# Four-layer network of token mixing, routed experts and dense FP8 layer

A Trainium2 kernel in raw Bass, and a series of changes to it. Each change is traced through the code, then its result is given.

The kernel is a sequence of stages, each a block in which the engines run their own loops and meet only through semaphores. In `fetch_stage` the Pool engine gathers K expert rows per token into `got[j]`, the Vector engine scales them by `w[j]` and sums them through `acc[j]` into `total[j]`, and the Tensor engine transposes into the PSUM tensors `ps`. The Vector engine then adds `ps` into `xT`, or, where `out_rows` is given, writes its sum with `total[j]` to `acc[j]`, which the Sync engine stores. The 16 token tiles run in pairs: tile `n = 2 * i + j` uses slot `j` in turn `i`, and `give` refills `picked[j]` and `w[j]` for the next turn. The semaphores `picks_ready`, `fetched[j]`, `step`, `staged_done`, `turned`, `added` and `stored[j]` carry the order between and within the engines.

## The inputs

The reference program's inputs, by name, type and shape:

~~~text
x: float32 [4, 512, 512]
fside_BxSxS_0: float32 [4, 512, 512]
cond_512: float32 [4, 128]
L0_cond_w: float32 [512]
L0_cond_u: float32 [512]
L0_ffn_gate_w: float32 [16, 512]
L0_ffn_gate_up_packed: int32 [16, 64, 768]
L0_ffn_gate_up_scales: float32 [16, 4, 768]
L0_ffn_down_packed: int32 [16, 48, 512]
L0_ffn_down_scales: float32 [16, 3, 512]
L0_ffn_shared_gate_up_packed: int32 [64, 768]
L0_ffn_shared_gate_up_scales: float32 [4, 768]
L0_ffn_shared_down_packed: int32 [48, 512]
L0_ffn_shared_down_scales: float32 [3, 512]
L1_cond_w: float32 [512]
L1_cond_u: float32 [512]
L1_ffn_gate_w: float32 [512, 64]
L1_ffn_gate_proj: float32 [64, 512, 192]
L1_ffn_up_proj: float32 [64, 512, 192]
L1_ffn_down_proj: float32 [64, 192, 512]
L2_cond_w: float32 [512]
L2_cond_u: float32 [512]
L2_ffn_w_gate: float32 [1408, 512]
L2_ffn_w_up: float32 [1408, 512]
L2_ffn_w_down: float32 [512, 1408]
L2_ffn_up_reorder_index: int32 [512]
L2_ffn_down_reorder_index: int32 [1408]
L3_cond_w: float32 [512]
L3_cond_u: float32 [512]
L3_ffn_router_w: float32 [64, 512]
L3_ffn_w1: float32 [64, 192, 512]
L3_ffn_v1: float32 [64, 192, 512]
L3_ffn_w2: float32 [64, 192, 512]
~~~

## The kernel

This version passes the check below. Parts that the changes do not touch are left out, as marked.

~~~python
import concourse.bass as bass
from concourse import mybir
from contextlib import ExitStack
FP32, BF16, INT32 = mybir.dt.float32, mybir.dt.bfloat16, mybir.dt.int32
FP8 = mybir.dt.float8e4
ALU = mybir.AluOpType
ACT = mybir.ActivationFunctionType
AX = mybir.AxisListType
P = 128
BATCH, SEQ, DIM = 4, 512, 512
TOKENS = BATCH * SEQ
CT = DIM // P
COND = 128
COLS = CT * TOKENS
TILES = COLS // SEQ
class Stage:
    def __init__(self, nc, name):
        self.nc, self.name, self.stack = nc, name, ExitStack()
        self.sems, self.waited = [], None
    def __enter__(self):
        self.stack.__enter__()
        return self
# ... lines 23 to 27 left out
    def sb(self, name, shape, dtype=FP32):
        return self.stack.enter_context(self.nc.sbuf_tensor(f"{self.name}_{name}", shape, dtype))
    def ps(self, name, shape, dtype=FP32):
        return self.stack.enter_context(self.nc.psum_tensor(f"{self.name}_{name}", shape, dtype))
    def sem(self, name):
        self.sems.append(self.nc.alloc_semaphore(f"{self.name}_{name}"))
        return self.sems[-1]
    def apart(self, eng, sem, value):
        if isinstance(value, int) and value <= 0:
            return
        if self.waited is None:
            self.waited = self.sem("waited")
        eng.wait_ge(sem, value)
        eng.sem_inc(self.waited, 1)
    def block(self):
        return self.stack.enter_context(self.nc.Block())
def after(eng, sem, value):
    if not isinstance(value, int) or value > 0:
        eng.wait_ge(sem, value)
def in_turns(eng, body, turns):
    body(0)
    with eng.Fori(1, turns) as i:
        body(i)
def in_pairs(eng, body, turns):
    in_turns(eng, lambda i: [body(i, j) for j in range(2)], turns)
LAYERS = 4
# ... lines 54 to 62 left out
        def _(sp):
            sp.dma_start(w[:, :, :], w_dram).then_inc(small_in, 16)
            sp.dma_start(u[:, :, :], u_dram).then_inc(small_in, 16)
            sp.dma_start(condT[:, :], cond_dram).then_inc(small_in, 16)
        @block.tensor
        def _(pe):
            pe.wait_ge(small_in, 48)
            pe.matmul(tf_ps[:, :], ones[:, :], condT[:, :], start=True, stop=True).then_inc(tf_sum, 1)
        @block.scalar
        def _(act):
            act.wait_ge(small_in, 48)
            act.activation(ew[:, :, :], w[:, :, :], ACT.Exp).then_inc(exps, 1)
            act.wait_ge(exps, 1)
            act.activation(dw[:, :, :], ew[:, :, :], ACT.Exp, scale=-1.0).then_inc(exps, 1)
            act.wait_ge(tf_sum, 1)
            act.activation(tf[:, :], tf_ps[:, :], ACT.Sigmoid).then_inc(exps, 1)
        @block.vector
        def _(dve):
            dve.wait_ge(exps, 3)
            dve.tensor_scalar(tfd[:, :], tf[:, :], 0.5, 0.5, ALU.mult, ALU.add)
            dve.tensor_scalar(tfs[:, :], tf[:, :], 0.2, 0.8, ALU.mult, ALU.add).then_inc(halves, 1)
            dve.wait_ge(halves, 1)
            per_b = lambda t: t[:, :].unsqueeze(1).broadcast_to([P, CT, BATCH])
            per_c = lambda t, n: t[:, n, :].unsqueeze(2).broadcast_to([P, CT, BATCH])
            grid = lambda t: t.rearrange("p (c b) -> p c b", b=BATCH)
            for n in range(LAYERS):
                dve.tensor_tensor(grid(decay[:, n, :]), per_c(dw, n), per_b(tfd), ALU.mult)
                dve.tensor_copy(grid(bonus[:, n, :]), per_c(u, n))
            dve.tensor_copy(grid(factor[:, :]), per_b(tfs))
def mix_stage(nc, name, xT, x_in, hT, f_dram, decay_of, bonus_of, factor_of, rounded, rounded_done):
    with Stage(nc, name) as s:
# ... lines 94 to 101 left out
        def _(sp):
            for j in range(2):
                sp.dma_start(f[:, j, :], f_dram[:, j * SEQ:(j + 1) * SEQ]).then_inc(f_in[j], 16)
            with sp.Fori(1, TILES // 2) as i:
                for j in range(2):
                    sp.wait_ge(h_done, 2 * i + (j - 1))
                    sp.dma_start(f[:, j, :], f_dram[:, bass.ds((2 * i + j) * SEQ, SEQ)]).then_inc(f_in[j], 16)
        @block.scalar
        def _(act):
            act.wait_ge(x_in, 16)
            with act.Fori(0, TILES) as n:
                tile = bass.ds(n * SEQ, SEQ)
                act.activation(hT[:, tile], xT[:, tile], ACT.Sigmoid).then_inc(sigmoids, 1)
            def tile_work(i, j):
                n = 2 * i + j
                after(act, h_done, n)
                act.wait_ge(clipped, 2 * n + 1)
                act.activation(ek[:, j, :], fm[:, j, :], ACT.Exp).then_inc(exps, 1)
                act.wait_ge(clipped, 2 * n + 2)
                act.activation(euk[:, j, :], um[:, j, :], ACT.Exp).then_inc(exps, 1)
            in_pairs(act, tile_work, TILES // 2)
        @block.gpsimd
        def _(pool):
            def tile_work(i, j):
                n = 2 * i + j
                for src, dst in rounded:
                    part = src.shape[0] // TILES
                    pool.dma_start(dst[bass.ds(n * part, part), :, :], src[bass.ds(n * part, part), :, :]).then_inc(rounded_done, 16)
                pool.wait_ge(exps, 2 * n + 1)
                pool.tensor_tensor(ekv[:, j, :], ek[:, j, :], f[:, j, :], ALU.mult).then_inc(products, 1)
                pool.wait_ge(exps, 2 * n + 2)
                pool.tensor_tensor(euv[:, j, :], euk[:, j, :], f[:, j, :], ALU.mult).then_inc(products, 1)
                pool.wait_ge(scans, 4 * n + 2)
                pool.tensor_tensor(nf[:, j, :], nf[:, j, :], nb[:, j, :], ALU.add).then_inc(pool_sums, 1)
                pool.wait_ge(pool_sums, 2 * n + 1)
                pool.wait_ge(products, 2 * n + 2)
                pool.tensor_tensor(num[:, j, :], nf[:, j, :], euv[:, j, :], ALU.add).then_inc(pool_sums, 1)
                pool.wait_ge(sums, 5 * n + 5)
                pool.wait_ge(sigmoids, TILES)
                tile = bass.ds(n * SEQ, SEQ)
                pool.tensor_tensor(hT[:, tile], hT[:, tile], tmp[:, j, :], ALU.mult).then_inc(h_done, 1)
            in_pairs(pool, tile_work, TILES // 2)
        @block.vector
        def _(dve):
            for j in range(2):
                dve.memset(nb[:, j, SEQ - 1:SEQ], 0.0)
                dve.memset(db[:, j, SEQ - 1:SEQ], 0.0)
            def tile_work(i, j):
                n = 2 * i + j
                decay = decay_of[:, bass.ds(n, 1)]
# ... lines 152 to 176 left out
NEG = -3.0e38
F8_INNER = 1408
F8_MAX = 448.0
FT = F8_INNER // P
TT = TOKENS // P
QUANT_STEPS = 9
EXPONENT = 0x7F800000
FIRST_BATCH = 8
# ... lines 185 to 203 left out
class Float8Weights:
    TURNS = FT
    def __init__(self, nc, keep, wg_dram, wu_dram, wd_dram, index_dram, row_scale_dram, out_scale_dram):
        self.nc, self.gate_up_dram, self.wd_dram, self.index_dram = nc, (wg_dram, wu_dram), wd_dram, index_dram
        self.row_scale_dram, self.out_scale_dram = row_scale_dram, out_scale_dram
        self.qwT = keep.sb("qwT", [P, CT, 2 * F8_INNER], BF16)
        self.qdT = keep.sb("qdT", [P, FT, DIM], BF16)
        self.row_scale, self.out_scale = keep.sb("row_scale", [P, 2 * F8_INNER]), keep.sb("out_scale", [P, DIM])
# ... lines 212 to 242 left out
    def gather(self, pool, i, j):
        self.s.apart(pool, self.picks_ready, 2 * i + j + 2)
        pool.indirect_dma_start(self.src[j][:, :], None, self.gate_up_dram[j],
                                bass.IndirectOffsetOnAxis(ap=self.picked[j][:, :], axis=0)).then_inc(self.src_in[j], 16)
    def turn(self, pe, i, j):
        m = 2 * i + j
# ... lines 249 to 267 left out
    def begin_vector(self, dve):
        dve.memset(self.index[:, FT:FT + 1], 0).then_inc(self.picks_ready, 1)
        dve.wait_ge(self.index_in, 16)
        for j in range(2):
            dve.tensor_copy(self.picked[j][:, :], self.index[:, 0:1]).then_inc(self.picks_ready, 1)
    def round(self, dve, i, j):
        m = 2 * i + j
        dve.wait_ge(self.src_in[j], 16 * (i + 1))
        quantize(self.s, dve, self.src[j][:, :], self.scale[:, bass.ds(i + j * FT, 1)], self.inv[:, :], self.inv20[:, :],
                 self.magic[:, 0:DIM], self.moved[:, 0:DIM], self.q[j][:, :], self.step, QUANT_STEPS * m,
                 lambda: after(dve, self.turned, m))
        dve.tensor_copy(self.picked[j][:, :], self.index[:, bass.ds(i + 1, 1)]).then_inc(self.picks_ready, 1)
    def round_down(self, dve, i):
        dve.wait_ge(self.d_in, 16 * (i + 1))
        quantize(self.s, dve, self.dsrc[:, :], self.scale_d[:, bass.ds(i, 1)], self.inv[:, :], self.inv20[:, :], self.magic[:, :],
                 self.moved[:, :], self.dq[:, :], self.d_step, QUANT_STEPS * i, lambda: after(dve, self.d_turned, i))
def float8_stage(nc, name, xT, hT, ident, ident_bf, weights):
    qwT, qdT, row_scale, out_scale = weights.qwT, weights.qdT, weights.row_scale, weights.out_scale
    with Stage(nc, name) as s:
        NB, NC = 4, F8_INNER // 4
# ... lines 288 to 312 left out
        def _(pool):
            h4 = hT[:, :].rearrange("p (k n) -> p k n", k=CT)
            def stage(i, j):
                after(pool, h_turned, i - 1)
                pool.tensor_copy(hs[j][:, :, :], h4[:, :, bass.ds(i * P, P)]).then_inc(hs_done, 1)
            def body(i, j, first, last):
                if first:
                    stage(0, 0)
                if not last:
                    stage(i + 1, 1 - j)
                after(pool, t_step, QUANT_STEPS * i)
                for b in range(NB):
                    n = NB * i + b
                    pool.wait_ge(u_scaled, n + 1)
                    pool.tensor_tensor(u[:, b, :], u[:, b, :], row_scale[:, F8_INNER + b * NC:F8_INNER + (b + 1) * NC], ALU.mult)\
                        .then_inc(u_whole, 1)
                    pool.wait_ge(u_whole, n + 1)
                    pool.wait_ge(sil_done, NB * i + b + 1)
                    pool.tensor_tensor(t[:, b * NC:(b + 1) * NC], sil[:, b, :], u[:, b, :], ALU.mult).then_inc(t_done, 1)
            tiles(pool, body)
# ... lines 333 to 417 left out
        def _(dve):
# ... lines 419 to 434 left out
            def add_x(i):
                dve.wait_ge(y_turned, i + 1)
                cols = x4[:, :, bass.ds(i * P, P)]
                dve.tensor_tensor(cols, cols, ps_yT[:, :, :], ALU.add).then_inc(x_done, 1)
            def body(i, j, first, last):
                if first:
# ... lines 441 to 455 left out
class Route:
    def __init__(self, routed, total, top, tile, capacity=None, seq_major=False):
        self.routed, self.total, self.top, self.tile, self.capacity, self.seq_major = routed, total, top, tile, capacity, seq_major
        self.picks = top + total - routed
# ... lines 460 to 463 left out
def token_cols(r, view, i):
    S = P // BATCH
# ... lines 466 to 469 left out
def route_stage(nc, name, r, hT, ident, ones, before, gw_dram, expert_dram, slot_of, weight_of, expert_row,
                fills, zeros):
    GT = SEQ // P
    E, R = r.total, r.routed
    width = max(R + (0 if r.top == 8 else 8 - r.top), 8)
    pad = width - R
    K = r.picks
    with Stage(nc, name) as s:
        gw = s.sb("gw", [P, CT, R])
        lgT, lg, rp = s.sb("lgT", [R, SEQ]), s.sb("lg", [P, GT, width]), s.sb("rp", [P, GT, width])
        m8, ex, wt = s.sb("m8", [P, GT, 8]), s.sb("ex", [P, GT, R]), s.sb("wt", [P, GT, R])
        total, rec, run, gsum = s.sb("total", [P, GT]), s.sb("rec", [P, GT]), s.sb("run", [P, E]), s.sb("gsum", [P, E])
        sel, weight, place = s.sb("sel", [P, TT, E]), s.sb("weight", [P, TT, E]), s.sb("place", [P, TT, E])
        counts, whole, tiles_of, zero_e = s.sb("counts", [P, E]), s.sb("whole", [P, E], INT32), s.sb("tiles_of", [P, E]), s.sb("zero_e", [P, E])
        ends, base, tile_id, hits = s.sb("ends", [P, E]), s.sb("base", [P, E]), s.sb("tile_id", [P, 2]), s.sb("hits", [P, E])
        expert_f, expert_i = s.sb("expert_f", [P, 2]), s.sb("expert_i", [P, 2], INT32)
        s8, hot = s.sb("s8", [P, TT, 8]), s.sb("hot", [P, GT, K, E])
        fits = s.sb("fits", [P, TT, E]) if r.capacity else None
        ps_lgT, ps_lg, ps_pos, ps_cnt = s.ps("ps_lgT", [R, SEQ]), s.ps("ps_lg", [P, GT, R]), s.ps("ps_pos", [P, GT, E]), s.ps("ps_cnt", [P, E])
        names = ("gw_in", "lgT_done", "lgT_kept", "lg_done", "step", "gap_done", "ex_done", "pos_done", "run_done", "counted",
                 "ids", "finish", "experts_out", "experts_in", "start", "filled")
        (gw_in, lgT_done, lgT_kept, lg_done, step, gap_done, ex_done, pos_done, run_done, counted, ids, finish, experts_out,
         experts_in, start, filled) = (s.sem(n) for n in names)
        sel_step = 1 + GT + (1 if r.top < 8 else 0) + GT + 1
        steps = sel_step + 7
        block = s.block()
        @block.sync
        def _(sp):
            sp.dma_start(gw[:, :, :], gw_dram).then_inc(gw_in, 16)
            for region in fills:
                rows, cols = region.shape
                parts = min(P, rows)
                sp.dma_start(region.rearrange("(p a) n -> p (a n)", p=parts),
                             zeros[:, :].bitcast(region.dtype)[0:parts, 0:rows * cols // parts]).then_inc(filled, 16)
            if not r.capacity:
                sp.wait_ge(counted, 2)
                sp.dma_start(expert_dram.rearrange("(c p) -> p c", p=P), expert_i[:, :], allow_slow_non_contiguous=True)\
                  .then_inc(experts_out, 16)
                sp.wait_ge(experts_out, 16)
                sp.dma_start(expert_row[:, :], expert_dram[0:r.tiles].unsqueeze(0)).then_inc(experts_in, 16)
                sp.wait_ge(experts_in, 16)
            sp.wait_ge(filled, 16 * len(fills))
        @block.gpsimd
        def _(pool):
            pool.iota(tile_id[:, :], [[P, 2]], base=0, channel_multiplier=1, allow_small_or_imprecise_dtypes=True).then_inc(ids, 1)
            if r.capacity:
                pool.iota(base[:, :], [[r.capacity, E]], base=0, channel_multiplier=0, allow_small_or_imprecise_dtypes=True)\
                    .then_inc(ids, 1)
        @block.tensor
        def _(pe):
# ... lines 520 to 528 left out
            def turn(g):
                s.apart(pe, lgT_kept, g + 1)
                for t in range(GT):
                    last = pe.transpose(ps_lg[:, t, :], lgT[:, t * P:(t + 1) * P], ident[0:R, 0:R])
                last.then_inc(lg_done, 1)
            def places(g):
                pe.wait_ge(step, steps * g + sel_step)
                for t in range(GT):
                    pe.matmul(ps_pos[:, t, :], before[:, :], sel[:, bass.ds(g * GT + t, 1), :].rearrange("p t e -> p (t e)"),
                              start=True, stop=False)
                    for e in range(t):
                        pe.matmul(ps_pos[:, t, :], ones[:, :], sel[:, bass.ds(g * GT + e, 1), :].rearrange("p t e -> p (t e)"),
                                  start=False, stop=False)
                    last = pe.matmul(ps_pos[:, t, :], ones[:, :], run[:, :], start=False, stop=True)
                last.then_inc(pos_done, 1)
            pe.wait_ge(gw_in, 16)
# ... lines 545 to 554 left out
        def _(act):
            with act.Fori(0, BATCH) as g:
                act.wait_ge(lgT_done, g + 1)
                act.activation(lgT[:, :], ps_lgT[:, :], ACT.Copy).then_inc(lgT_kept, 1)
                act.wait_ge(gap_done, g + 1)
                act.activation(ex[:, :, :], rp[:, :, 0:R], ACT.Exp).then_inc(ex_done, 1)
        @block.vector
        def _(dve):
# ... lines 563 to 569 left out
            with dve.Fori(0, BATCH) as g:
                n = 0
                tiles = bass.ds(g * GT, GT)
                def link(ins):
                    nonlocal n
                    n += 1
                    ins.then_inc(step, 1)
                    s.apart(dve, step, steps * g + n)
                dve.wait_ge(lg_done, g + 1)
                link(dve.tensor_copy(lg[:, :, 0:R], ps_lg[:, :, :]))
# ... lines 580 to 587 left out
                dve.tensor_tensor(rp[:, :, 0:R], lg[:, :, 0:R], m8[:, :, 0:1].broadcast_to([P, GT, R]), ALU.subtract)\
                   .then_inc(gap_done, 1)
                s.apart(dve, ex_done, g + 1)
                link(dve.tensor_tensor(wt[:, :, :], ex[:, :, :], sel[:, tiles, 0:R], ALU.mult))
                link(dve.tensor_reduce(total[:, :], wt[:, :, :], AX.X, ALU.add))
                link(dve.reciprocal(rec[:, :], total[:, :]))
                link(dve.tensor_tensor(weight[:, tiles, 0:R], wt[:, :, :], rec[:, :].unsqueeze(2).broadcast_to([P, GT, R]), ALU.mult))
                s.apart(dve, pos_done, g + 1)
                link(dve.tensor_copy(place[:, tiles, :], ps_pos[:, :, :]))
                link(dve.tensor_reduce(gsum[:, :], sel[:, tiles, :].rearrange("p t e -> p e t"), AX.X, ALU.add))
# ... lines 598 to 605 left out
            dve.wait_ge(ids, 2 if r.capacity else 1)
            over_e = lambda t: t[:, :].unsqueeze(1).broadcast_to([P, TT, E])
            if r.capacity:
                then(dve.tensor_scalar(fits[:, :, :], place[:, :, :], float(r.capacity), None, ALU.is_lt))
# ... lines 610 to 612 left out
            else:
                dve.wait_ge(run_done, 1)
                then(dve.tensor_scalar(counts[:, :], ps_cnt[:, :], float(r.tile - 1), None, ALU.add))
                then(dve.tensor_copy(whole[:, :], counts[:, :]))
                then(dve.tensor_scalar(whole[:, :], whole[:, :], r.tile.bit_length() - 1, None, ALU.logical_shift_right))
                then(dve.tensor_copy(tiles_of[:, :], whole[:, :]))
                then(dve.tensor_tensor_scan(ends[:, :], tiles_of[:, :], zero_e[:, :], 0.0, ALU.add, ALU.add))
                then(dve.tensor_tensor(base[:, :], ends[:, :], tiles_of[:, :], ALU.subtract))
                then(dve.tensor_scalar(base[:, :], base[:, :], float(r.tile), None, ALU.mult))
                for c in range(2):
                    then(dve.tensor_scalar(hits[:, :], ends[:, :], tile_id[:, c:c + 1], None, ALU.is_le))
# ... lines 624 to 628 left out
            then(dve.tensor_scalar(place[:, :, :], place[:, :, :], -1.0, None, ALU.add))
            for t in range(TT):
                dve.max(s8[:, t, :], place[:, t, :])
            then(dve.memset(hits[:, 0:1], 0.0))
            then(dve.tensor_copy(slot_of[:, :, :], s8[:, :, 0:K]))
            for g in range(BATCH):
                tiles = slice(g * GT, (g + 1) * GT)
                per_pick = lambda t: t[:, tiles, :].unsqueeze(2).broadcast_to([P, GT, K, E])
                then(dve.tensor_tensor(hot[:, :, :, :], per_pick(place), s8[:, tiles, 0:K].unsqueeze(3).broadcast_to([P, GT, K, E]),
                                       ALU.is_equal))
                then(dve.tensor_tensor(hot[:, :, :, :], hot[:, :, :, :], per_pick(weight), ALU.mult))
                then(dve.tensor_reduce(weight_of[:, tiles, :], hot[:, :, :, :], AX.X, ALU.add))
def send_turns(eng, tile_work, side, side_turn, turns=None):
    pairs = TT // 2
    if side is None:
        in_pairs(eng, tile_work, pairs)
        return
    def both(i, third):
        for j in range(2):
            tile_work(i, j)
            side_turn(i, j, False)
        if third:
            side_turn(i, None, True)
# ... lines 652 to 654 left out
    with eng.Fori(CT, pairs) as i:
        both(i, False)
    with eng.Fori(pairs, turns or side.TURNS) as i:
        for j in range(2):
            side_turn(i, j, False)
def send_stage(nc, name, r, dtype, hT, ident, slot_of, x_rows, beside=None):
    K = r.picks
    with Stage(nc, name) as s:
        staged, rows = [s.sb(f"staged{j}", [P, CT, P]) for j in range(2)], [s.sb(f"rows{j}", [P, DIM], dtype) for j in range(2)]
        picked = [s.sb(f"picked{j}", [P, K], INT32) for j in range(2)]
        ps = [s.ps(f"ps{j}", [P, DIM]) for j in range(2)]
        staged_done, turned, kept, row_kept = (
            s.sem(n) for n in ("staged_done", "turned", "kept", "row_kept"))
        sent = [s.sem(f"sent{j}") for j in range(2)]
        view = hT[:, :].rearrange("p (k n) -> p k n", k=CT)
        side = beside(s) if beside else None
# ... lines 671 to 673 left out
            def _(sp):
                side.sync(sp)
        @block.vector
        def _(dve):
            def tile_work(i, j):
                n = 2 * i + j
                after(dve, turned, n)
                for kt, cols in enumerate(token_cols(r, view, n)):
                    dst = staged[j][:, kt, :]
                    if r.seq_major:
                        dst = dst.rearrange("p (s b) -> p s b", b=BATCH)
                    last = dve.tensor_copy(dst, cols)
                last.then_inc(staged_done, 1)
                after(dve, sent[j], 16 * K * i)
                dve.tensor_copy(picked[j][:, :], slot_of[:, bass.ds(n, 1), :].rearrange("p t k -> p (t k)")).then_inc(kept, 1)
            if side:
                side.begin_vector(dve)
            send_turns(dve, tile_work, side, lambda i, j, down: side.round_down(dve, i) if down else side.round(dve, i, j))
        @block.tensor
        def _(pe):
            def tile_work(i, j):
                n = 2 * i + j
                pe.wait_ge(staged_done, n + 1)
                after(pe, row_kept, n)
                for kt in range(CT):
                    last = pe.transpose(ps[j][:, kt * P:(kt + 1) * P], staged[j][:, kt, :], ident[:, :])
                last.then_inc(turned, 1)
            send_turns(pe, tile_work, side, lambda i, j, down: side.turn_down(pe, i) if down else side.turn(pe, i, j))
        @block.scalar
        def _(act):
            def tile_work(i, j):
                act.wait_ge(turned, 2 * i + j + 1)
                after(act, sent[j], 16 * K * i)
                act.activation(rows[j][:, :], ps[j][:, :], ACT.Copy).then_inc(row_kept, 1)
            send_turns(act, tile_work, side, lambda i, j, down: side.keep_down(act, i) if down else side.keep(act, i, j))
        @block.gpsimd
        def _(pool):
            def tile_work(i, j):
                pool.wait_ge(row_kept, 2 * i + j + 1)
                s.apart(pool, kept, 2 * i + j + 1)
                for k in range(K):
                    off = bass.IndirectOffsetOnAxis(ap=picked[j][:, k:k + 1], axis=0)
                    if r.capacity:
                        pool.indirect_dma_start(x_rows, off, rows[j][:, :], None, bounds_check=r.slots - 1, oob_is_err=False)\
                            .then_inc(sent[j], 16)
                    else:
                        pool.indirect_dma_start(x_rows, off, rows[j][:, :], None).then_inc(sent[j], 16)
            if side:
                for j in range(2):
                    side.gather(pool, 0, j)
            send_turns(pool, tile_work, side, lambda i, j, down: None if down else side.gather(pool, i + 1, j),
                       side.TURNS - 1 if side else None)
            for j in range(2):
                pool.wait_ge(sent[j], 16 * K * TT // 2)
def fetch_stage(nc, name, r, dtype, out_dtype, xT, ident_out, slot_of, weight_of, y_rows, ident, out_rows=None):
    K = r.picks
    with Stage(nc, name) as s:
        picked, w = [s.sb(f"picked{j}", [P, K], INT32) for j in range(2)], [s.sb(f"w{j}", [P, K]) for j in range(2)]
        got = [s.sb(f"got{j}", [P, K, DIM], dtype) for j in range(2)]
        acc = [s.sb(f"acc{j}", [P, DIM]) for j in range(2)]
        total = [s.sb(f"total{j}", [P, DIM], out_dtype) for j in range(2)]
        staged = [s.sb(f"staged{j}", [P, CT, P]) for j in range(2)]
        ps = [s.ps(f"ps{j}", [P, CT, P], out_dtype) for j in range(2)]
        picks_ready, step, turned, added, staged_done = (s.sem(n) for n in ("picks_ready", "step", "turned", "added", "staged_done"))
        fetched, stored = [s.sem(f"fetched{j}") for j in range(2)], [s.sem(f"stored{j}") for j in range(2)]
        view = xT[:, :].rearrange("p (k n) -> p k n", k=CT)
        block = s.block()
        @block.gpsimd
        def _(pool):
            def tile_work(i, j):
                s.apart(pool, picks_ready, 2 * i + j + 1)
                for k in range(K):
                    pool.indirect_dma_start(got[j][:, k, :], None, y_rows,
                                            bass.IndirectOffsetOnAxis(ap=picked[j][:, k:k + 1], axis=0)).then_inc(fetched[j], 16)
            in_pairs(pool, tile_work, TT // 2)
        @block.tensor
        def _(pe):
            def tile_work(i, j):
                n = 2 * i + j
                if out_rows is None:
                    pe.wait_ge(step, K * (n + 1))
                    after(pe, added, n)
                    for kt in range(CT):
                        last = pe.transpose(ps[j][:, kt, :], total[j][:, kt * P:(kt + 1) * P], ident_out[:, :])
                else:
                    pe.wait_ge(staged_done, n + 1)
                    after(pe, added, n)
                    for kt in range(CT):
                        last = pe.transpose(ps[j][:, kt, :], staged[j][:, kt, :], ident[:, :])
                last.then_inc(turned, 1)
            in_pairs(pe, tile_work, TT // 2)
        @block.vector
        def _(dve):
            def give(i, j):
                n = 2 * i + j
                dve.tensor_copy(picked[j][:, :], slot_of[:, bass.ds(n, 1), :].rearrange("p t k -> p (t k)"))
                dve.tensor_copy(w[j][:, :], weight_of[:, bass.ds(n, 1), :].rearrange("p t k -> p (t k)")).then_inc(picks_ready, 1)
            def tile(i, j, more):
                n = 2 * i + j
                if out_rows is not None:
                    after(dve, turned, n)
                    for kt, cols in enumerate(token_cols(r, view, n)):
                        dst = staged[j][:, kt, :]
                        if r.seq_major:
                            dst = dst.rearrange("p (s b) -> p s b", b=BATCH)
                        last = dve.tensor_copy(dst, cols)
                    last.then_inc(staged_done, 1)
                    s.apart(dve, stored[j], 16 * i)
                dve.wait_ge(fetched[j], 16 * K * (i + 1))
                dve.tensor_scalar(acc[j][:, :], got[j][:, 0, :], w[j][:, 0:1], None, ALU.mult).then_inc(step, 1)
                for k in range(1, K):
                    dve.wait_ge(step, K * n + k)
                    dst = total[j] if k == K - 1 else acc[j]
                    dve.scalar_tensor_tensor(dst[:, :], got[j][:, k, :], w[j][:, k:k + 1], acc[j][:, :], ALU.mult, ALU.add)\
                       .then_inc(step, 1)
                dve.wait_ge(turned, n + 1)
                if out_rows is None:
                    cols = view[:, :, bass.ds(n * P, P)]
                    dve.tensor_tensor(cols, cols, ps[j][:, :, :], ALU.add).then_inc(added, 1)
                else:
                    dve.wait_ge(step, K * (n + 1))
                    dve.tensor_tensor(acc[j][:, :], total[j][:, :], ps[j][:, :, :].rearrange("p k n -> p (k n)"), ALU.add)\
                       .then_inc(added, 1)
                if more:
                    give(i + 1, j)
            for j in range(2):
                give(0, j)
            def tile_work(i, j):
                tile(i, j, True)
            in_pairs(dve, tile_work, TT // 2 - 1)
            for j in range(2):
                tile(TT // 2 - 1, j, False)
        @block.sync
        def _(sp):
            if out_rows is not None:
                def tile_work(i, j):
                    sp.wait_ge(added, 2 * i + j + 1)
                    sp.dma_start(out_rows[bass.ds((2 * i + j) * P, P), :], acc[j][:, :]).then_inc(stored[j], 16)
                in_pairs(sp, tile_work, TT // 2)
                for j in range(2):
                    sp.wait_ge(stored[j], 16 * (TT // 2))
RING = 4
class Tile:
    def __init__(self, q, j):
        self.q, self.j, self.n = q, j, RING * q + j
    def back(self, k):
        return Tile(self.q + (self.j - k) // RING, (self.j - k) % RING)
    def exists(self, tiles):
        return not isinstance(self.n, int) or 0 <= self.n < tiles
def ring_steps(eng, body, tiles, lag, beside=False, looped=None):
    def side_turn(turn):
        for h in range(2):
            for j in range(RING):
                body(Tile(2 * turn + h, j), turn, h)
    done = 2
    if beside:
        side_turn(0)
        with eng.Fori(1, TILES // 2 - 1) as turn:
            side_turn(turn)
        side_turn(TILES // 2 - 1)
        done = TILES
    else:
        for n in range(done * RING):
            body(Tile(n // RING, n % RING), None, None)
    rounds = min(tiles - 1, looped or tiles) // RING
    with eng.Fori(done, rounds) as q:
        for j in range(RING):
            body(Tile(q, j), None, None)
    for n in range(rounds * RING, tiles + lag):
        body(Tile(n // RING, n % RING), None, None)
def tiles_stage(nc, name, r, dtype, inner, ident, x_rows, y_rows, gu_dram, d_dram, expert_row=None,
                beside=None):
    T, n_t = r.tile, r.tiles
    IP = P if inner % P == 0 else 96
    IC = inner // IP
    low = dtype == BF16
    joined = 2 * inner <= SEQ
    with Stage(nc, name) as s:
        ring = lambda n, shape, d=dtype, count=RING: [s.sb(f"{n}{j}", shape, d) for j in range(count)]
        wgu, wd = ring("wgu", [P, CT, 2 * inner]), ring("wd", [IP, IC, DIM])
        xg, xgT = ring("xg", [T, DIM]), ring("xgT", [P, CT, T])
        sil, mid, midT, y = ring("sil", [T, inner]), ring("mid", [T, inner]), ring("midT", [IP, IC, T]), ring("y", [T, DIM])
        if low:
            gu, den = ring("gu", [T, 2 * inner]), s.sb("den", [T, inner], dtype)
        ps_x = s.ps("ps_x", [P, CT, T], dtype)
        ps_g = [s.ps(f"ps_g{j}", [T, SEQ]) for j in range(2)]
        ps_u = ps_g if joined else [s.ps(f"ps_u{j}", [T, SEQ]) for j in range(2)]
        u_at = inner if joined else 0
        ps_m, ps_y = s.ps("ps_m", [IP, IC, T], dtype), s.ps("ps_y", [T, DIM])
        gu_in, down_in, xg_in, y_out = ([s.sem(f"{n}{j}") for j in range(RING)] for n in ("gu_in", "down_in", "xg_in", "y_out"))
        names = ("x_turned", "x_kept", "gu_done", "gu_kept", "act_done", "mid_done", "m_turned", "m_kept", "y_done", "y_kept", "chain")
        x_turned, x_kept, gu_done, gu_kept, act_done, mid_done, m_turned, m_kept, y_done, y_kept, chain = (s.sem(n) for n in names)
        side = beside(s) if beside else None
        block = s.block()
# ... lines 868 to 876 left out
        def _(sp):
            if side:
                side.begin_sync(sp)
            def expert(t):
                return t.n if expert_row is None else sp.value_load(expert_row[0:1, bass.ds(t.n, 1)], min_val=0, max_val=r.total - 1)
            def step(t, turn, h):
                if t.exists(n_t):
# ... lines 884 to 899 left out
        def _(pool):
            def step(t, turn, h):
                d = t.back(3)
                if d.exists(n_t):
                    pool.wait_ge(y_kept, d.n + 1)
                    pool.dma_start(y_rows[bass.ds(d.n * T, T), :], y[d.j][:, :]).then_inc(y_out[d.j], 16)
                if turn is not None:
                    side.gpsimd(pool, turn, h, t.j)
            if side:
                side.begin_gpsimd(pool)
            ring_steps(pool, step, n_t, 3, beside=side is not None, looped=looped)
            for j in range(RING):
                pool.wait_ge(y_out[j], 16 * ((n_t + RING - 1 - j) // RING))
        @block.tensor
        def _(pe):
            def turn_x(t):
                s.apart(pe, x_kept, t.n)
                s.apart(pe, xg_in[t.j], 16 * (t.q + 1))
                for kt in range(CT):
                    last = pe.transpose(ps_x[:, kt, :], xg[t.j][:, kt * P:(kt + 1) * P], ident[0:T, 0:T])
                last.then_inc(x_turned, 1)
            def gate_up(t):
# ... lines 922 to 925 left out
                halves = ((ps_g, 0, 2 * inner),) if joined else ((ps_g, 0, inner), (ps_u, inner, 2 * inner))
                for ps, lo, hi in halves:
                    for kt in range(CT):
                        last = pe.matmul(ps[b][:, 0:hi - lo], xgT[t.j][:, kt, :], wgu[t.j][:, kt, lo:hi],
                                         start=kt == 0, stop=kt == CT - 1)
                last.then_inc(gu_done, 1)
            def turn_mid(t):
                s.apart(pe, mid_done, t.n + 1)
                s.apart(pe, m_kept, t.n)
                for c in range(IC):
                    last = pe.transpose(ps_m[:, c, :], mid[t.j][:, c * IP:(c + 1) * IP], ident[0:T, 0:T])
                last.then_inc(m_turned, 1)
            def down(t):
# ... lines 939 to 1026 left out
def unpack_stage(nc, name, experts, words_dram, scales_dram, out_dram):
    G = scales_dram.shape[0] // experts
    N = words_dram.shape[1]
    W = 16 * G
    PER = 16 * (1 + 2 * G)
    pairs = experts // 2
    with Stage(nc, name) as s:
        words, scales = [s.sb(f"words{j}", [P, N], INT32) for j in range(2)], [s.sb(f"scales{j}", [P, N]) for j in range(2)]
        out = [s.sb(f"out{j}", [P, 8, N]) for j in range(2)]
        mags, signs = ([[s.sb(f"{n}{j}{odd}", [P, N], INT32) for odd in range(2)] for j in range(2)] for n in ("mag", "sign"))
        mag_mask, sign_mask = s.sb("mag_mask", [P, 1], INT32), s.sb("sign_mask", [P, 1], INT32)
        loaded, stored = [s.sem(f"loaded{j}") for j in range(2)], [s.sem(f"stored{j}") for j in range(2)]
        masks, step, unpacked = s.sem("masks"), s.sem("step"), s.sem("unpacked")
        block = s.block()
        @block.sync
        def _(sp):
            def load(i, j, count=2):
                n = 2 * i + j
                sp.dma_start(words[j][0:count * W, :], words_dram[bass.ds(n * 2 * W, count * W), :]).then_inc(loaded[j], 16)
                for g in range(count * G):
                    sp.dma_start(scales[j][16 * g:16 * g + 16, :], scales_dram[bass.ds(n * 2 * G + g, 1), :].broadcast_to([16, N]))\
                      .then_inc(loaded[j], 16)
            for j in range(2):
                load(0, j)
            with sp.Fori(1, pairs // 2) as i:
                for j in range(2):
                    sp.wait_ge(unpacked, 2 * i + j - 1)
                    load(i, j)
            sp.wait_ge(unpacked, pairs - 1)
            load(pairs // 2, 0, count=1)
        @block.vector
        def _(dve):
# ... lines 1059 to 1061 left out
            def pair(i, j, count=2):
                n = 2 * i + j
                rows, mag, sign = count * W, mags[j], signs[j]
                w = words[j][0:rows, :]
                masked = lambda m: m[0:rows, :].broadcast_to([rows, N])
                dve.wait_ge(loaded[j], PER * i + 16 * (1 + count * G))
                dve.scalar_tensor_tensor(mag[0][0:rows, :], w, 2, masked(mag_mask), ALU.logical_shift_left, ALU.bitwise_and)
# ... lines 1069 to 1090 left out
        def _(act):
            def store(i, j, count=2):
                n = 2 * i + j
                act.wait_ge(unpacked, n + 1)
                for e in range(count):
                    dst = out_dram[bass.ds(2 * n + e, 1), :, :].rearrange("e (a r) (k n) -> k r (e a) n", r=16, k=G)
                    for k in range(G):
                        rows = slice(16 * (G * e + k), 16 * (G * e + k + 1))
                        act.dma_start(dst[k], out[j][rows, :, :]).then_inc(stored[j], 16)
            def tile_work(i, j):
                store(i, j)
            in_pairs(act, tile_work, pairs // 2)
            store(pairs // 2, 0, count=1)
            act.wait_ge(stored[0], 16 * G * (pairs + 1))
            act.wait_ge(stored[1], 16 * G * pairs)
class Ratios:
    LATER = LAYERS - 1
    def __init__(self, s, space, f_dram, decay, bonus, factor, ratio_dram):
# ... lines 1109 to 1117 left out
        self.f_in, self.stored = [s.sem(f"f_in{j}") for j in range(2)], [s.sem(f"stored{j}") for j in range(self.LATER)]
    def load(self, sp, c, h, first=False):
        if not first:
            sp.wait_ge(self.sums, 5 * self.LATER * (c - 1))
# ... lines 1122 to 1187 left out
    def store(self, act, c, l):
        act.wait_ge(self.ratio_done, self.LATER * c + l + 1)
        act.dma_start(self.ratio_dram[l][:, bass.ds(c * SEQ, SEQ)], self.out[l]).then_inc(self.stored[l], 16)
    def end_scalar(self, act):
        self.store(act, TILES - 1, self.LATER - 1)
        for l in range(self.LATER):
            act.wait_ge(self.stored[l], 16 * TILES)
    def begin_gpsimd(self, pool):
        pool.wait_ge(self.ek_done, 1)
        pool.tensor_tensor(self.ekv[0], self.ek[0], self.f[0], ALU.mult).then_inc(self.ekv_done, 1)
    def gpsimd(self, pool, turn, h, j):
        c = 2 * turn + h
        if j < self.LATER:
            m = self.LATER * c + j
            m2 = (self.LATER * h + j) % 2
            add = lambda a, b: pool.tensor_tensor(a, a, b, ALU.add).then_inc(self.sums, 1)
            pool.wait_ge(self.eu_done, m + 1)
            if not (isinstance(m, int) and m == 0):
# ... lines 1206 to 1216 left out
def apply_stage(nc, name, xT, hT, ratio_dram):
    N, PART = 4, COLS // 4
# ... lines 1219 to 1223 left out
        def _(sp):
            for k in range(N):
                sp.dma_start(ratio[k][:, :], ratio_dram[:, k * PART:(k + 1) * PART]).then_inc(ratio_in[k], 16)
        @block.scalar
        def _(act):
            for k in range(N):
                part = slice(k * PART, (k + 1) * PART)
                act.activation(hT[:, part], xT[:, part], ACT.Sigmoid).then_inc(sigmoids, 1)
        @block.vector
        def _(dve):
            for k in range(N):
                part = slice(k * PART, (k + 1) * PART)
                dve.wait_ge(ratio_in[k], 16)
                dve.wait_ge(sigmoids, k + 1)
                dve.tensor_tensor(hT[:, part], hT[:, part], ratio[k][:, :], ALU.mult)
ZEROS = 4096
def program(nc, x, f, cond, mix_w, mix_u, l0_router, l0_gate_up, l0_gate_up_scales, l0_down, l0_down_scales,
            l1_router, l1_gate_up, l1_down, l2_gate, l2_up, l2_down, l2_index, l3_router, l3_gate_up, l3_down,
            identity, earlier, out_rows):
    def scratch(name, shape, dtype=FP32):
        return nc.dram_tensor(name, shape, dtype, kind="Internal").ap()
# ... lines 1245 to 1249 left out
    with Stage(nc, "all") as a:
# ... lines 1251 to 1255 left out
        with Stage(nc, "start") as s:
            block = s.block()
            @block.sync
            def _(sp):
                for dst, src in ((ident, identity), (before, earlier)):
                    sp.dma_start(dst[:, :], src).then_inc(constants_in, 16)
                sp.dma_start(xT[:, :], x).then_inc(x_in, 16)
                sp.wait_ge(constants_in, 32)
            @block.vector
            def _(dve):
                dve.memset(ones[:, :], 1.0)
                dve.memset(zeros[:, :], 0.0)
                dve.wait_ge(constants_in, 32)
                dve.tensor_copy(ident_bf[:, :], ident[:, :])
        def sparse(layer, r, dtype, inner, router, gate_up, down, out=None, beside=None, beside_send=None):
            ident_in = ident_bf if dtype == BF16 else ident
            x_rows, y_rows = (scratch(f"l{layer}_{n}_rows", [r.rows, DIM], dtype) for n in ("x", "y"))
# ... lines 1273 to 1296 left out
            def _(pool):
                pool.wait_ge(weights_rounded, 2 * 16 * TILES)
# ... lines 1299 to 1313 left out
def _columns(w):
    return _by_nibble(w, 0).reshape(CT, P).T
def _router(w):
    return _by_nibble(w, 0).reshape(CT, P, -1).transpose(1, 0, 2)
def kernel(**inputs):
# ... lines 1319 to 1348 left out
    for name, a in arrays.items():
        arrays[name] = np.ascontiguousarray(a)
        args[name] = nc.dram_tensor(f"in_{name}", a.shape, mybir.dt.from_np(a.dtype), kind="ExternalInput").ap()
    out = nc.dram_tensor("out_rows", [TOKENS, DIM], FP32, kind="ExternalOutput").ap()
# ... lines 1353 to 1358 left out
~~~

## The check

Each version is built for the chip and then run in the instruction-level simulator with its race detector on. The run must end, and the outputs must be finite and agree with the reference within bounds. A version can fail by a data race (a PSUM bank conflict among them), a semaphore race, a deadlock, NaN or inf, wrong values, a read of memory that it has not written, or a refusal by the build. The simulator fills memory that was never written with NaN and refuses most reads of bytes that still belong to an earlier tile.

## Change 1, to the kernel above

This one passes the check and is taken as given; some later changes start from it.

~~~diff
--- before.py
+++ after.py
@@ -726,16 +726,16 @@
             for j in range(2):
                 pool.wait_ge(sent[j], 16 * K * TT // 2)
 def fetch_stage(nc, name, r, dtype, out_dtype, xT, ident_out, slot_of, weight_of, y_rows, ident, out_rows=None):
-    K = r.picks
+    K, B = r.picks, 4
     with Stage(nc, name) as s:
-        picked, w = [s.sb(f"picked{j}", [P, K], INT32) for j in range(2)], [s.sb(f"w{j}", [P, K]) for j in range(2)]
-        got = [s.sb(f"got{j}", [P, K, DIM], dtype) for j in range(2)]
-        acc = [s.sb(f"acc{j}", [P, DIM]) for j in range(2)]
-        total = [s.sb(f"total{j}", [P, DIM], out_dtype) for j in range(2)]
-        staged = [s.sb(f"staged{j}", [P, CT, P]) for j in range(2)]
+        picked, w = [s.sb(f"picked{j}", [P, K], INT32) for j in range(B)], [s.sb(f"w{j}", [P, K]) for j in range(B)]
+        got = [s.sb(f"got{j}", [P, K, DIM], dtype) for j in range(B)]
+        acc = [s.sb(f"acc{j}", [P, DIM]) for j in range(B)]
+        total = [s.sb(f"total{j}", [P, DIM], out_dtype) for j in range(B)]
+        staged = [s.sb(f"staged{j}", [P, CT, P]) for j in range(B)]
         ps = [s.ps(f"ps{j}", [P, CT, P], out_dtype) for j in range(2)]
         picks_ready, step, turned, added, staged_done = (s.sem(n) for n in ("picks_ready", "step", "turned", "added", "staged_done"))
-        fetched, stored = [s.sem(f"fetched{j}") for j in range(2)], [s.sem(f"stored{j}") for j in range(2)]
+        fetched, stored = [s.sem(f"fetched{j}") for j in range(B)], [s.sem(f"stored{j}") for j in range(B)]
         view = xT[:, :].rearrange("p (k n) -> p k n", k=CT)
         block = s.block()
         @block.gpsimd
~~~

## Change 2, on top of change 1

~~~diff
--- before.py
+++ after.py
@@ -741,27 +741,27 @@
         @block.gpsimd
         def _(pool):
             def tile_work(i, j):
-                s.apart(pool, picks_ready, 2 * i + j + 1)
+                s.apart(pool, picks_ready, B * i + j + 1)
                 for k in range(K):
                     pool.indirect_dma_start(got[j][:, k, :], None, y_rows,
                                             bass.IndirectOffsetOnAxis(ap=picked[j][:, k:k + 1], axis=0)).then_inc(fetched[j], 16)
-            in_pairs(pool, tile_work, TT // 2)
+            in_turns(pool, lambda i: [tile_work(i, j) for j in range(B)], TT // B)
         @block.tensor
         def _(pe):
             def tile_work(i, j):
-                n = 2 * i + j
+                n = B * i + j
                 if out_rows is None:
                     pe.wait_ge(step, K * (n + 1))
                     after(pe, added, n)
                     for kt in range(CT):
-                        last = pe.transpose(ps[j][:, kt, :], total[j][:, kt * P:(kt + 1) * P], ident_out[:, :])
+                        last = pe.transpose(ps[j % 2][:, kt, :], total[j][:, kt * P:(kt + 1) * P], ident_out[:, :])
                 else:
                     pe.wait_ge(staged_done, n + 1)
                     after(pe, added, n)
                     for kt in range(CT):
-                        last = pe.transpose(ps[j][:, kt, :], staged[j][:, kt, :], ident[:, :])
+                        last = pe.transpose(ps[j % 2][:, kt, :], staged[j][:, kt, :], ident[:, :])
                 last.then_inc(turned, 1)
-            in_pairs(pe, tile_work, TT // 2)
+            in_turns(pe, lambda i: [tile_work(i, j) for j in range(B)], TT // B)
         @block.vector
         def _(dve):
             def give(i, j):
@@ -789,29 +789,29 @@
                 dve.wait_ge(turned, n + 1)
                 if out_rows is None:
                     cols = view[:, :, bass.ds(n * P, P)]
-                    dve.tensor_tensor(cols, cols, ps[j][:, :, :], ALU.add).then_inc(added, 1)
+                    dve.tensor_tensor(cols, cols, ps[j % 2][:, :, :], ALU.add).then_inc(added, 1)
                 else:
                     dve.wait_ge(step, K * (n + 1))
-                    dve.tensor_tensor(acc[j][:, :], total[j][:, :], ps[j][:, :, :].rearrange("p k n -> p (k n)"), ALU.add)\
+                    dve.tensor_tensor(acc[j][:, :], total[j][:, :], ps[j % 2][:, :, :].rearrange("p k n -> p (k n)"), ALU.add)\
                        .then_inc(added, 1)
                 if more:
                     give(i + 1, j)
-            for j in range(2):
+            for j in range(B):
                 give(0, j)
             def tile_work(i, j):
                 tile(i, j, True)
-            in_pairs(dve, tile_work, TT // 2 - 1)
-            for j in range(2):
-                tile(TT // 2 - 1, j, False)
+            in_turns(dve, lambda i: [tile_work(i, j) for j in range(B)], TT // B - 1)
+            for j in range(B):
+                tile(TT // B - 1, j, False)
         @block.sync
         def _(sp):
             if out_rows is not None:
                 def tile_work(i, j):
-                    sp.wait_ge(added, 2 * i + j + 1)
-                    sp.dma_start(out_rows[bass.ds((2 * i + j) * P, P), :], acc[j][:, :]).then_inc(stored[j], 16)
-                in_pairs(sp, tile_work, TT // 2)
-                for j in range(2):
-                    sp.wait_ge(stored[j], 16 * (TT // 2))
+                    sp.wait_ge(added, B * i + j + 1)
+                    sp.dma_start(out_rows[bass.ds((B * i + j) * P, P), :], acc[j][:, :]).then_inc(stored[j], 16)
+                in_turns(sp, lambda i: [tile_work(i, j) for j in range(B)], TT // B)
+                for j in range(B):
+                    sp.wait_ge(stored[j], 16 * (TT // B))
 RING = 4
 class Tile:
     def __init__(self, q, j):
~~~

The change moves the loops of `fetch_stage` to turns of `B` tiles, numbers tiles `B * i + j` on the Pool, Tensor and Sync engines, and indexes `ps` with `j % 2`. Two things are to be checked: whether `n` in `give` names the token tile whose rows the gather's turn fetches, and whether `n` in `tile` makes the waits on `turned` and `step` match the tile being processed.

`give(i + 1, j)` closes `tile(i, j, True)`, so at the end of turn 0 it reads `slot_of` at `n = 2 * 1 + j`, tiles 2 to 5. The Pool and Tensor engines number turn 1 as tiles 4 to 7. The largest `n` on the Vector engine is 2 * 3 + 3 = 9, so tiles 10 to 15 are never added. This fault shows only when outputs are compared, and an ordering fault is met before that.

Each tile adds K to `step`. In turn 0 `n` equals `j`, the waits match, and the turn leaves `step` at 4K. In turn 1, slot 0, the `tensor_scalar` writes `acc[0]` and raises `step` to 4K + 1. With `n = 2`, `dve.wait_ge(step, K * n + k)` at k = 1 asks for 2K + 1, which turn 0 has already passed.

The `scalar_tensor_tensor` therefore reads `acc[0]` with nothing holding it behind that write. The Trainium skill's page "VectorE: DVE Perf Modes" says issue order alone does not make such a same-engine read safe, so this is a data race on `acc[0]`.

Verdict: it fails with a data race.

Result: the version failed with a data race.

~~~text
RaceCondition: Single-core race (core 0)
READ(fetch0_acc0) without proper synchronization with prior op WRITE(fetch0_acc0) which is DVE instruction #1186, but this READ is only synchronized with DVE instructions through #1182.
Prior Instruction I-6701 : DVE TensorScalarPtr wait:S[fetch0_fetched0]>=R[DVE_tmp_6698] out=[dt.float32@fetch0_acc0_set:[[512, 128], [1, 512]]] in=[dt.float32@fetch0_got0_set:[[2560, 128], [1, 512]], dt.float32@fetch0_w0_set:[[5, 128], [1, 1]]] op0=AluOpType.mult reverse0=False op1=AluOpType.bypass reverse1=False apply_transpose=False is_tensor_scalar_addr=False is_scalar_tensor_tensor=False is_tensor_tensor_scan=False negate_second_output=False  update:S[fetch0_step]++1
[cut]
~~~

## Change 3, on top of change 1

~~~diff
--- before.py
+++ after.py
@@ -741,35 +741,35 @@
         @block.gpsimd
         def _(pool):
             def tile_work(i, j):
-                s.apart(pool, picks_ready, 2 * i + j + 1)
+                s.apart(pool, picks_ready, B * i + j + 1)
                 for k in range(K):
                     pool.indirect_dma_start(got[j][:, k, :], None, y_rows,
                                             bass.IndirectOffsetOnAxis(ap=picked[j][:, k:k + 1], axis=0)).then_inc(fetched[j], 16)
-            in_pairs(pool, tile_work, TT // 2)
+            in_turns(pool, lambda i: [tile_work(i, j) for j in range(B)], TT // B)
         @block.tensor
         def _(pe):
             def tile_work(i, j):
-                n = 2 * i + j
+                n = B * i + j
                 if out_rows is None:
                     pe.wait_ge(step, K * (n + 1))
                     after(pe, added, n)
                     for kt in range(CT):
-                        last = pe.transpose(ps[j][:, kt, :], total[j][:, kt * P:(kt + 1) * P], ident_out[:, :])
+                        last = pe.transpose(ps[j % 2][:, kt, :], total[j][:, kt * P:(kt + 1) * P], ident_out[:, :])
                 else:
                     pe.wait_ge(staged_done, n + 1)
                     after(pe, added, n)
                     for kt in range(CT):
-                        last = pe.transpose(ps[j][:, kt, :], staged[j][:, kt, :], ident[:, :])
+                        last = pe.transpose(ps[j % 2][:, kt, :], staged[j][:, kt, :], ident[:, :])
                 last.then_inc(turned, 1)
-            in_pairs(pe, tile_work, TT // 2)
+            in_turns(pe, lambda i: [tile_work(i, j) for j in range(B)], TT // B)
         @block.vector
         def _(dve):
             def give(i, j):
-                n = 2 * i + j
+                n = B * i + j
                 dve.tensor_copy(picked[j][:, :], slot_of[:, bass.ds(n, 1), :].rearrange("p t k -> p (t k)"))
                 dve.tensor_copy(w[j][:, :], weight_of[:, bass.ds(n, 1), :].rearrange("p t k -> p (t k)")).then_inc(picks_ready, 1)
             def tile(i, j, more):
-                n = 2 * i + j
+                n = B * i + j
                 if out_rows is not None:
                     after(dve, turned, n)
                     for kt, cols in enumerate(token_cols(r, view, n)):
@@ -789,29 +789,29 @@
                 dve.wait_ge(turned, n + 1)
                 if out_rows is None:
                     cols = view[:, :, bass.ds(n * P, P)]
-                    dve.tensor_tensor(cols, cols, ps[j][:, :, :], ALU.add).then_inc(added, 1)
+                    dve.tensor_tensor(cols, cols, ps[j % 2][:, :, :], ALU.add).then_inc(added, 1)
                 else:
                     dve.wait_ge(step, K * (n + 1))
-                    dve.tensor_tensor(acc[j][:, :], total[j][:, :], ps[j][:, :, :].rearrange("p k n -> p (k n)"), ALU.add)\
+                    dve.tensor_tensor(acc[j][:, :], total[j][:, :], ps[j % 2][:, :, :].rearrange("p k n -> p (k n)"), ALU.add)\
                        .then_inc(added, 1)
                 if more:
                     give(i + 1, j)
-            for j in range(2):
+            for j in range(B):
                 give(0, j)
             def tile_work(i, j):
                 tile(i, j, True)
-            in_pairs(dve, tile_work, TT // 2 - 1)
-            for j in range(2):
-                tile(TT // 2 - 1, j, False)
+            in_turns(dve, lambda i: [tile_work(i, j) for j in range(B)], TT // B - 1)
+            for j in range(B):
+                tile(TT // B - 1, j, False)
         @block.sync
         def _(sp):
             if out_rows is not None:
                 def tile_work(i, j):
-                    sp.wait_ge(added, 2 * i + j + 1)
-                    sp.dma_start(out_rows[bass.ds((2 * i + j) * P, P), :], acc[j][:, :]).then_inc(stored[j], 16)
-                in_pairs(sp, tile_work, TT // 2)
-                for j in range(2):
-                    sp.wait_ge(stored[j], 16 * (TT // 2))
+                    sp.wait_ge(added, B * i + j + 1)
+                    sp.dma_start(out_rows[bass.ds((B * i + j) * P, P), :], acc[j][:, :]).then_inc(stored[j], 16)
+                in_turns(sp, lambda i: [tile_work(i, j) for j in range(B)], TT // B)
+                for j in range(B):
+                    sp.wait_ge(stored[j], 16 * (TT // B))
 RING = 4
 class Tile:
     def __init__(self, q, j):
~~~

The change moves all loops of `fetch_stage` to turns of `B` tiles, numbers tiles `B * i + j` on every engine, and indexes `ps` with `j % 2`. Two things are to be checked: whether the wait on `added` keeps a transpose from overwriting a `ps[j % 2]` still to be read, and whether `give` rewrites `picked[j]` and `w[j]` only after their last readers have finished.

Tile `n = B * i + j` writes `ps[j % 2]`, and since `B` is even, the previous user of that tensor is tile n - 2. The add of tile n waits for `turned` at n + 1, so `added` cannot pass n before tile n is transposed. `after(pe, added, n)` thus means that tiles 0 to n - 1 have been added, the read for n - 2 among them. In the other direction, `turned` rises on the last transpose, and matmuls finish in program order by the Trainium skill's page "TensorE: Matmul & The Clock Gate". Both directions are ordered.

`give(i + 1, j)` ends `tile(i, j, True)`. That tile waited for `fetched[j]` at 16K(i + 1), the full count of every gather issued for slot `j`, so `picked[j]` is free. It also waited for `turned` at n + 1, behind the Tensor engine's wait for `step` at K(n + 1), or for `step` itself with `out_rows`; the reads of `w[j]` and `got[j]` are done.

The gives number 4 + 3 * 4 = 16, and the last gather waits for 4 * 3 + 3 + 1 = 16, so every wait on `picks_ready` is met.

Verdict: it passes the check.

Result: the version passed the check.

## Change 4, on top of change 3

~~~diff
--- before.py
+++ after.py
@@ -741,7 +741,7 @@
         @block.gpsimd
         def _(pool):
             def tile_work(i, j):
-                s.apart(pool, picks_ready, B * i + j + 1)
+                s.apart(pool, picks_ready, 2 * i + j + 1)
                 for k in range(K):
                     pool.indirect_dma_start(got[j][:, k, :], None, y_rows,
                                             bass.IndirectOffsetOnAxis(ap=picked[j][:, k:k + 1], axis=0)).then_inc(fetched[j], 16)
~~~

The change makes the Pool engine's wait on `picks_ready` in `fetch_stage` use `2 * i + j + 1` instead of `B * i + j + 1`, with turns still of `B` tiles. Two things are to be checked: whether that count implies `give` has written `picked[j]` for turn `i`, and whether it implies the Vector engine has finished reading `got[j]` before the next gather writes it.

The Vector engine first runs `give(0, j)` for four slots, which brings `picks_ready` to 4. `give(1, 0)`, at the end of tile 0, makes it 5. In turn 1, slot 0, the Pool engine now asks for 2 * 1 + 0 + 1 = 3. In turn 0 it already waited for 4 at slot 3, so this wait holds nothing back. The gather can read `picked[0]` while it still holds the slots of tile 0, and tile 4 would then be built from tile 0's rows.

The same count was the only line that kept a gather off a buffer still in use, because the Pool engine never waits on `step` or `turned`. Tile 0's `tensor_scalar` reads `got[0][:, 0, :]` after the four initial gives and before `give(1, 0)`. The turn 1 gather with k = 0 writes those bytes, ordered only behind the initial gives.

The read of `got[0]` precedes any rewrite of `picked[0]` in the Vector engine's stream, so a gather that runs ahead of `give(1, 0)` meets this conflict before the one on `picked[0]`. It is a data race on `got[0]`, between the gather's write and that read.

Verdict: it fails with a data race.

Result: the version failed with a data race.

~~~text
RaceCondition: Single-core race (core 0)
WRITE(fetch0_got0) without proper synchronization with prior op READ(fetch0_got0) which is DVE instruction #1154, but this WRITE is only synchronized with DVE instructions through #1153. The current op is SDMA packets on SWDGE queue 0 (qPoolDynamic) engines 0,1,2,3,4,5,6,7,8,9,10,11,12,13,14,15 (#229 on engine 0).
Prior Instruction I-6636 : DVE TensorScalarPtr wait:S[fetch0_fetched0]>=80 out=[dt.float32@fetch0_acc0_set:[[512, 128], [1, 512]]] in=[dt.float32@fetch0_got0_set:[[2560, 128], [1, 512]], dt.float32@fetch0_w0_set:[[5, 128], [1, 1]]] op0=AluOpType.mult reverse0=False op1=AluOpType.bypass reverse1=False apply_transpose=False is_tensor_scalar_addr=False is_scalar_tensor_tensor=False is_tensor_tensor_scan=False negate_second_output=False  update:S[fetch0_step]++1
[cut]
~~~
